# A change to a kernel

A Trainium2 kernel in raw Bass. Each change is traced through the code before it is run; then its result is given, and at the end why.

## The inputs

The reference program's inputs, by name, type and shape:

~~~text
x: float32 [4096, 256]
adj: int32 [4096, 4096]
L0_gnn_W_self: float32 [256, 256]
L0_gnn_b_self: float32 [256]
L0_gnn_W_nb: float32 [256, 256]
L0_gnn_b_nb: float32 [256]
L0_gnn_W_comb: float32 [512, 256]
L0_gnn_b_comb: float32 [256]
L0_ffn_Wg: float32 [256, 8]
L0_ffn_bg: float32 [8]
L0_ffn_W1: float32 [8, 256, 256]
L0_ffn_b1: float32 [8, 256]
L0_ffn_W2: float32 [8, 256, 256]
L0_ffn_b2: float32 [8, 256]
~~~

## The kernel

This version passes the check below. Parts that the changes do not touch are left out, as marked.

~~~python
import math
from contextlib import ExitStack
import concourse.bass as bass
from concourse import mybir
ALU = mybir.AluOpType
ACT = mybir.ActivationFunctionType
AX = mybir.AxisListType
F32 = mybir.dt.float32
F16 = mybir.dt.float16
F8 = mybir.dt.float8e4
BF16 = mybir.dt.bfloat16
I32 = mybir.dt.int32
U32 = mybir.dt.uint32
P = 128
Q = 32
G = P // Q
EPS = 1e-5
XS = 2.0 ** 11
def gnn_moe_kernel(nc, x, adj, W_self, b_self, W_nb, b_nb, W_comb, b_comb, Wg, bg, W1, b1, W2, b2, out):
    N, D = x.shape
    E, _, H = W1.shape
    NT = N // P
    B = 4
    NG = NT // B
    KT = D // P
    NQ = N // G
    TT = 2 * P
    CAP = N + TT
    ET = (2 * N + E * (TT - 1)) // TT
    EA = -(-(N - E * (TT - 1)) // TT)
    EB = ET - EA
    DUM = ET - 2 * N // TT
    ROWS = E * CAP + DUM * TT
    RW = D + 4
    TOK, EXP0, W0, DW = D, D + 1, D + 2, D + 3
    SEG = NG // 2 + 1
    RUNS = SEG * E
    def done_by(k):
        return (2 * B * P * (max(k, NG // 2 - 1) + 1) + E * (TT - 1)) // TT
    assert D == H == 2 * P and N % (G * P) == 0 and E == 8 and B == 4
    xs_dram = nc.dram_tensor("dispatched", (ROWS, RW), F32, kind="Internal").ap()
    yp_dram = nc.dram_tensor("pair_out", (2 * N, D), F32, kind="Internal").ap()
# ... lines 43 to 47 left out
    with ExitStack() as ctx:
        def sb(name, shape, dt):
            return ctx.enter_context(nc.sbuf_tensor(name, shape, dt))
        def sem(name):
            return ctx.enter_context(nc.semaphore(name))
        bank = [ctx.enter_context(nc.psum_tensor(f"bank{i}", [P, 512], F32)) for i in range(8)]
# ... lines 54 to 60 left out
        cbank = bank[1]
# ... lines 62 to 79 left out
        wg_f = sb("wg_f", [P, KT, E], F32)
# ... lines 81 to 83 left out
        bcol = sb("bcol", [P, 2, KT], F32)
# ... lines 85 to 88 left out
        ones = sb("ones", [P, P], F16)
# ... lines 90 to 134 left out
        NQT = N // TT
# ... lines 136 to 149 left out
        RY = 8
# ... lines 151 to 159 left out
        def cut_setup(n):
            cuts[0] += n
            assert cuts[0] <= 2 * E * KT * H
            return setup_mem[:, cuts[0] - n:cuts[0]]
        wraw = cut_setup(4 * KT * D).rearrange("p (w t n) -> p w t n", w=4, t=KT)
# ... lines 165 to 169 left out
        identf = cut_setup(P)
        bbig = cut_setup(2 * KT * P).rearrange("p (w t n) -> p w t n", w=2, t=KT)
        ZR = 8
        zT = cut_setup(ZR * 2 * KT * P).bitcast(F16).rearrange("p (r h q n) -> p r h q n", r=ZR, h=2, q=2 * KT)
        b2_bc = z_flat[:, :].bitcast(F32)[:, 0:E * H].rearrange("p (e n) -> p e n", e=E)
        ring = stage[:, :, :, :].rearrange("p a b c -> p (a b c)").bitcast(F32)
        def cut(n):
            cuts[1] += n
            assert cuts[1] <= 8 * NQ
            return ring[:, cuts[1] - n:cuts[1]]
        R = 8
# ... lines 181 to 189 left out
        Y = len(yin)
        late = z_lo[:, :, :].rearrange("p t n -> p (t n)").bitcast(F32)
        taken = [0]
        def cut_late(n):
            taken[0] += n
            assert taken[0] <= NT * D // 2
            return late[:, taken[0] - n:taken[0]]
# ... lines 197 to 203 left out
        passed = cut_late(2 * RUNS).rearrange("p (a r) -> p a r", a=2)
        col = cut_late(2)
        runi = cut_late(EB).bitcast(I32)
        diag = cut_late(EB).bitcast(F16).rearrange("p (a t) -> p a t", a=2)
        tabps = fold[0][:, 0:2 * EB]
        etp16 = [b_[:, :].bitcast(F16) for b_ in tps]
        mask32 = [mask[:, i].rearrange("p b j -> p (b j)").bitcast(U32).rearrange("p (b k w) -> p b k w", b=G, k=NG) for i in range(2)]
        maskT32 = [maskT[:, i].bitcast(U32).rearrange("p (k b w) -> p b k w", b=G, k=NG) for i in range(4)]
        maskT8 = [maskT[:, i].rearrange("p (k m e) -> p k m e", k=NG, e=B) for i in range(4)]
        s_w, s_small, s_bc, s_b12 = sem("weights_loaded"), sem("small_loaded"), sem("rows_of_biases_loaded"), sem("expert_biases_loaded")
        s_x = [sem("x0_loaded"), sem("x1_loaded"), sem("x2_loaded"), sem("x4_loaded"), sem("x6_loaded")]
        s_iot, s_b2 = sem("table_iotas"), sem("b2_loaded")
        s_io, s_cst, s_idt, s_pad = sem("iotas"), sem("constants"), sem("identity"), sem("pad_rows")
        s_wtp, s_wtc, s_fold, s_wfh, s_scw = (sem(n) for n in (
            "weights_transposed", "wT_copied", "weights_folded", "fold_hi", "fold_scales"))
        s_gi = sem("gather_indices")
        s_fmx, s_fmr, s_fch, s_wf, s_bb, s_cp, s_cb = (sem(n) for n in (
            "fold_max", "fold_max_sums", "fold_chain", "fold_split", "bias_spread", "const_product", "const_row"))
        s_st, s_ve, s_rs, s_nb = sem("stats_chain"), sem("variance"), sem("rstd"), sem("norm_scales")
        s_xhA, s_xhP, s_ztp, s_zth, s_ztl = (sem(n) for n in (
            "normalised_by_scalar", "normalised_by_pool", "z_transposed", "zT_hi", "zT_lo"))
        s_up, s_sp, s_uh, s_ul, s_self, s_sfc = (sem(n) for n in (
            "neighbour_product", "self_product", "neighbour_hi", "neighbour_lo", "self_copied", "self_and_const"))
        s_adj = [sem(f"adj_loaded{i}") for i in range(4)]
        s_mD, s_mA, s_T, s_mm = sem("mask_by_vector"), sem("mask_by_scalar"), sem("mask_transposed"), sem("neighbours_summed")
        s_dg, s_ts, s_x1, s_s2, s_ve2, s_rs2 = (sem(n) for n in (
            "degree_chain", "acc_read", "x1_made", "stats2_chain", "variance2", "rstd2"))
        s_xh2, s_hi2, s_lo2, s_tp2, s_xT2, s_lgp = (sem(n) for n in (
            "normalised2", "hi2", "lo2", "transposed2", "transposed2_copied", "logits_product"))
        s_lg = sem("logits")
        s_rc, s_both, s_sl, s_rkp, s_slot = (sem(n) for n in ("route_chain", "one_hots", "slot_chain", "ranks", "slots"))
        s_sc = [sem("first_half_dispatched"), sem("second_half_dispatched")]
        s_ew, s_emx, s_emr, s_ech, s_es, s_eh, s_el = (sem(n) for n in (
            "expert_weights_loaded", "expert_max", "expert_max_sums", "expert_chain", "expert_scales",
            "expert_hi", "expert_lo"))
        s_tch, s_tab, s_dum = (sem(n) for n in ("table_chain", "tables", "dummies_written"))
        s_padw, s_gap, s_pow, s_eb = sem("pads_written"), sem("logit_gaps"), sem("gap_powers"), sem("power_base")
        s_er = [sem(f"expert_rows_loaded{i}") for i in range(R)]
        s_etp, s_idc, s_exT, s_ehp, s_eg, s_ehi, s_elo, s_eyp, s_ey = (sem(n) for n in (
            "e_transposed", "e_numbers_copied", "e_transposed_copied", "e_hidden_product", "e_hidden", "e_hidden_hi", "e_hidden_lo",
            "e_out_product", "e_out"))
        s_ysc = [sem(f"outputs_scattered{i}") for i in range(RY)]
        s_padr, s_yh, s_tdg, s_tps = sem("pad_places"), sem("last_half_of_pairs_loaded"), sem("table_columns"), sem("table_spread")
        s_g2, s_gt = sem("gate_steps"), sem("outputs_weighted")
        s_yl, s_o1, s_o2, s_out = [sem(f"pairs_loaded{i}") for i in range(Y)], sem("first_added"), sem("second_added"), sem("out_written")
        class Chain:
            def __init__(self, eng, s, base):
                self.eng, self.s, self.base, self.n = eng, s, base, 0
            def __call__(self, ins):
                self.n += 1
                ins.then_inc(self.s, 1)
                self.eng.wait_ge(self.s, self.base + self.n)
        def flat(a, t):
            return a[:, at(t), :].rearrange("p o n -> p (o n)")
        def spread(a, n=B):
            return a[:, :].rearrange("p (o e) -> p o e", o=1).to_broadcast((P, n, E))
        def at(t, n=1):
            return slice(t, t + n) if isinstance(t, int) else bass.ds(t, n)
        def div(t, u, known, lag, n):
            return (known - lag) // n if known is not None else (unroll[0] // n) * kreg[0] + (u - lag) // n
        kreg, unroll = [None], [B]
        X1, NORM, LOGIT, SCORE, HOT, SLOT = 3, 4, 5, 6, 9, 11
        PT, PL, PR = 2, 3, 8
        EMAX, ESCALE, ESPLIT, PM = 3, 4, 5, 2
        GATE_STEPS = NT + SLOT - B + 1
        def steps(eng, step, peel, end, total=None, tail=0):
            run(eng, step, None, end)
        def run(eng, step, loops, end, n=B, done=0):
            for t in range(done, end):
                step(t, t, t)
        LAST_RANKS, EARLY_PE, EARLY_DVE = NT + PR - B, 1, 1
        TAB1 = EA
        def live(known, lag, total=None):
            total = NT if total is None else total
            return known is None or 0 <= known - lag < total
        def write_pad(eng, e):
            row = eng.value_load(padrow[0:1, e:e + 1], min_val=0, max_val=ROWS - TT)
            eng.dma_start(xs_dram[bass.ds(row, TT), :].rearrange("(p s) n -> p s n", s=2),
                          pad[:, :, :].to_broadcast((P, 2, RW))).then_inc(s_padw, 16)
        OWN, PAIRS, AHEAD = 2 * B, NT // 2, 5
        UNIT = 2.0 ** -19
        def z_row(t):
            return z_hi[:, at(t), 0:D].rearrange("p o d -> p (o d)")
        def pair(ps):
            return ps[:, :].rearrange("p (a d) -> p a d", a=2)
        def x_row(t):
            return rows_f[:, at(t), 0:D].rearrange("p o d -> p (o d)")
        MASKS, HELD = (0, 2, 5, 8, 11, 13), 4
        FIRST = len(MASKS)
        def load_experts(eng, held, lags, t, u, known):
            kept = {j: r for j, r in held.get("tiles", {}).items() if u > 0}
            held["tiles"] = {}
            for lag in lags:
                if live(known, lag, ET):
                    held[lag] = kept.get(u - lag)
                    if held[lag] is None:
                        held[lag] = eng.value_load(tab[0:1, 1, at(t - lag)], min_val=0, max_val=E - 1)
                    kept[u - lag] = held[lag]
            held["tiles"] = {j: r for j, r in kept.items() if j > u - max(lags)}
        XCUT = (0, 1, 2, 4, 6, NG)
        def load_x(eng, i, quadrants):
            a, b = XCUT[i:i + 2]
            for g in quadrants:
                eng.dma_start(x_sb[Q * g:Q * g + Q, B * a:B * b, :].rearrange("p (k e) d -> p k (e d)", e=B),
                              x_v[g, a:b].rearrange("k c n -> c k n")).then_inc(s_x[i], 16)
        def write_half(eng, h):
            eng.wait_ge(s_o2, NG + h)
            t = NT - B + h * B // 2
            for g in range(G):
                eng.dma_start(out_v[g, NG - 1, :, h * B // 2 * D:(h + 1) * B // 2 * D],
                              x_sb[Q * g:Q * g + Q, t:t + B // 2, :].rearrange("p e d -> p (e d)")).then_inc(s_out, 16)
        def apart(eng):
            eng.nop(nofuse=True)
        block = ctx.enter_context(nc.Block())
        @block.sync
        def _(sp):
            for w, m in enumerate((W_self, W_nb)):
                sp.dma_start(wraw[:, w], m.rearrange("(t p) n -> p t n", p=P)).then_inc(s_w, 16)
            for i in range(3):
                load_x(sp, i, (0, 1))
            sp.dma_start(wg_f[:, :, :], Wg.rearrange("(t p) n -> p t n", p=P)).then_inc(s_small, 16)
            for w, b_ in enumerate((b_self, b_nb)):
                sp.dma_start(bcol[:, w, :], b_.rearrange("(t p) -> p t", p=P), allow_slow_non_contiguous=True).then_inc(s_small, 16)
            for i in range(3, len(XCUT) - 1):
                load_x(sp, i, (0, 1))
            def load_adj(t):
                s = 2 * (t % 2)
                if t >= 2:
                    sp.wait_ge(s_mD, t - 1)
                for b in range(2):
                    for g in (0, 2, 1, 3):
                        sp.dma_start(stage[Q * g:Q * g + Q, s, b, :], adj_v[t // B, t % B, g, :, b, :]).then_inc(s_adj[s], 16)
            def load_expert(k):
                if k:
                    sp.wait_ge(s_el, 2 * k)
                for w, m in enumerate((W1, W2)):
                    sp.dma_start(wst[:, w], m[k].rearrange("(t p) n -> p t n", p=P)).then_inc(s_ew, 16)
            def write_dummy(i):
                q = E * CAP + i * TT
                sp.dma_start(xs_dram[q:q + TT, :].rearrange("(p s) n -> p s n", s=2),
                             pad[:, :, :].to_broadcast((P, 2, RW))).then_inc(s_dum, 16)
            for t in range(NT):
                load_adj(t)
                if t == 0:
                    sp.dma_start(const_bc[:, :], b_comb.rearrange("(o n) -> o n", o=1).to_broadcast((P, D))).then_inc(s_bc, 16)
                    sp.dma_start(bg_bc[:, :], bg.rearrange("(o n) -> o n", o=1).to_broadcast((P, E))).then_inc(s_bc, 16)
                if t % B == 3:
                    load_expert((t - 3) // B)
# ... lines 352 to 392 left out
            def write_out(k):
                sp.wait_ge(s_o2, k + 1)
                for g in range(G):
                    sp.dma_start(out_v[g, k], x_sb[Q * g:Q * g + Q, B * k:B * k + B, :].rearrange("p e d -> p (e d)")).then_inc(s_out, 16)
# ... lines 397 to 408 left out
        def _(pool):
# ... lines 410 to 416 left out
            gp.iota(tio[:, :], [[1, EA]], base=0, **small).then_inc(s_iot, 1)
            gp.iota(tileP[:, :], [[0, 1]], base=0, channel_multiplier=TT, allow_small_or_imprecise_dtypes=True).then_inc(s_iot, 1)
            gp.memset(ebase[:, :, :], math.e).then_inc(s_eb, 1)
            gp.iota(row32[:, :, TOK:TOK + 1], [[2 * B * P, NG], [2, B], [0, 1]], base=0, channel_multiplier=2 * B).then_inc(s_io, 1)
# ... lines 421 to 430 left out
            def rstd(k):
                pool.wait_ge(s_ve, k + 1)
                gp.tensor_tensor(rs[:, at(B * k, B)], ve[:, at(B * k, B)], mhalf[:, :], ALU.pow).then_inc(s_rs, 1)
                pool.wait_ge(s_rs, k + 1)
                gp.tensor_tensor(nbx[:, at(B * k, B)], mean[:, at(B * k, B)], rs[:, at(B * k, B)], ALU.mult).then_inc(s_nb, 1)
            def gather(t):
                s = 2 * (t % 2) + 1
                if t >= 2:
                    pool.wait_ge(s_mA, t - 1)
                for b in (2, 3):
                    gp.indirect_dma_start(
                        out=stage[:, s, b - 2, :], out_offset=None, in_=adj_q[:, :],
                        in_offset=bass.IndirectOffsetOnAxis(ap=gidx[:, 0:1], axis=0),
                        element_offset=(b * NQ + t // B * P + t % B) * N).then_inc(s_adj[s], 16)
            def dispatch(t):
                pool.wait_ge(s_lo2, t + 1)
                pool.wait_ge(s_hi2, t + 1)
                pool.wait_ge(s_slot, t // B + 1)
                for c in range(2):
                    gp.indirect_dma_start(
                        out=xs_dram[:, :], out_offset=bass.IndirectOffsetOnAxis(ap=slot[:, t, c:c + 1], axis=0),
                        in_=rows_f[:, t, :], in_offset=None).then_inc(s_sc[t // (NT // 2)], 16)
            def powers_of_e(k):
                if k == 0:
                    pool.wait_ge(s_eb, 1)
                pool.wait_ge(s_gap, k + 1)
                gp.tensor_tensor(egap[:, :, :], ebase[:, :, :], dgap[:, :, :], ALU.pow).then_inc(s_pow, 1)
            def normalise(t):
                gp.tensor_scalar(x_row(t), flat(x_sb, t), rs[:, at(t)], nbx[:, at(t)], ALU.mult, ALU.add).then_inc(s_xhP, 1)
            def self_and_const(k):
                if k == 0:
                    pool.wait_ge(s_cb, 1)
                pool.wait_ge(s_self, 2 * k + 2)
                gp.tensor_tensor(rows_f[:, at(B * k, B), 0:D], rows_f[:, at(B * k, B), 0:D],
                                 const_bc[:, :].rearrange("p (o d) -> p o d", o=1).to_broadcast((P, B, D)), ALU.add).then_inc(s_sfc, 1)
            for k in range(NG):
                rstd(k)
                if k == 1:
                    gather(0)
                if k >= OWN // B:
                    pool.wait_ge(s_nb, k + 1)
                    for t in range(B * k, B * k + B):
                        normalise(t)
                if k in (3, 5, 6):
                    gather((3, 5, 6).index(k) + 1)
            pool.dma_start(b1c[:, :, :], b1.rearrange("e (t p) -> p e t", p=P), allow_slow_non_contiguous=True).then_inc(s_b12, 16)
            self_and_const(0)
            self_and_const(1)
            gather(4)
            self_and_const(2)
            self_and_const(3)
            gather(5)
            self_and_const(4)
            self_and_const(5)
            gather(6)
            self_and_const(6)
            gather(7)
            self_and_const(7)
            LAST_POWERS = NT + X1
            sent = 0
            for s in range(GATE_STEPS + 1):
                if s > HOT and s % B == (HOT + 1) % B and (s - HOT) // B < NG - 1:
                    powers_of_e((s - HOT) // B)
                if s == LAST_POWERS:
                    powers_of_e(NG - 1)
                if 0 <= s - X1 < NT:
                    t = s - X1
                    pool.wait_ge(s_ve2, t + 1)
                    gp.tensor_tensor(rs[:, t:t + 1], ve[:, t:t + 1], mhalf[:, 0:1], ALU.pow).then_inc(s_rs2, 1)
                if PL + 2 <= s < NT:
                    pool.wait_ge(s_lgp, s - PL - 1)
                if FIRST <= s < NT - 2:
                    gather(s + 2)
                for _ in range(1 if s < NT - 2 else 2):
                    if sent < B * ((s - SLOT + (s == LAST_POWERS - 1)) // B + 1):
                        dispatch(sent)
                        sent += 1
            def scatter(t):
                a = t % RY
                pool.wait_ge(s_idc, t + 1)
                pool.wait_ge(s_gt, t + 1)
                for s in range(2):
                    gp.indirect_dma_start(
                        out=yp_dram[:, :], out_offset=bass.IndirectOffsetOnAxis(ap=enum[:, a, s:s + 1], axis=0),
                        in_=ysb[:, a, s, :], in_offset=None, bounds_check=2 * N - 1, oob_is_err=False).then_inc(s_ysc[a], 16)
# ... lines 516 to 518 left out
        def _(act):
            sc = nc.scalar
            act.dma_start(wraw[:, 2:4].rearrange("p w t n -> p (w t) n"),
                          W_comb.rearrange("(t p) n -> p t n", p=P)).then_inc(s_w, 16)
            for i in range(len(XCUT) - 1):
                load_x(act, i, (2, 3))
            act.wait_ge(s_cst, 1)
            sc.activation(unused[:, :], m100[:, :], ACT.Sigmoid)
            def masks(t, u, known):
                s = 2 * (u % 2) + 1
                act.wait_ge(s_adj[s], 32 * (div(t, u, known, 0, 2) + 1))
                if known is None or known >= 2:
                    act.wait_ge(s_T, t - 1)
                apart(act)
                sc.activation(mask[:, u % 2, 2:4, :], stage[:, s], ACT.Sigmoid, bias=m100[:, 0:1], scale=200.0,
                              saturate=False).then_inc(s_mA, 1)
            def normalise(k):
                act.wait_ge(s_nb, k + 1)
                for t in range(B * k, B * k + B):
                    sc.activation(x_row(t), flat(x_sb, t), ACT.Identity, bias=nbx[:, at(t)], scale=rs[:, at(t)]).then_inc(s_xhA, 1)
            def zt_hi(i):
                act.wait_ge(s_ztp, i + 1)
                if i >= ZR:
                    act.wait_ge(s_sp, i - ZR + 1)
                sc.copy(zT[:, i % ZR, 0].rearrange("p q n -> p (q n)"), zps[i % 3][:, :]).then_inc(s_zth, 1)
# ... lines 544 to 546 left out
            for k in range(OWN // B):
                normalise(k)
            for i in range(AHEAD - 1):
                zt_hi(i)
            act.wait_ge(s_scw, 2)
            for w in range(KT):
                sc.activation(wf[:, 0, w, :], fold[w][:, :], ACT.Copy, scale=scw[:, 0:1]).then_inc(s_wfh, 1)
            zt_hi(AHEAD - 1)
            for i in range(PAIRS):
                act.wait_ge(s_up, i + 1)
                sc.activation(z_hi[:, at(2 * i, 2), 0:D], pair(ups[i % 2]), ACT.Copy, scale=UNIT).then_inc(s_uh, 1)
                act.wait_ge(s_sp, i + 1)
                sc.activation(rows_f[:, at(2 * i, 2), 0:D], pair(sps[i % 2]), ACT.Copy, scale=scw[:, 2:3]).then_inc(s_self, 1)
                if i + AHEAD < PAIRS:
                    zt_hi(i + AHEAD)
                if i in MASKS:
                    t = MASKS.index(i)
                    masks(t, t, t)
            def main_step(t, u, known):
                if live(known, LOGIT):
                    act.wait_ge(s_tp2, t - LOGIT + 1)
                    if known is None or known - LOGIT >= 1:
                        act.wait_ge(s_lgp, t - LOGIT)
                    apart(act)
                    sc.copy(xT[:, :], tp2[:, :]).then_inc(s_xT2, 1)
                if live(known, NORM):
                    act.wait_ge(s_xh2, t - NORM + 1)
                    apart(act)
                    sc.copy(row16[:, at(t - NORM), 0:D].rearrange("p o d -> p (o d)"), xh[:, (u - NORM) % 2, :]).then_inc(s_hi2, 1)
                if live(known, 0) and known >= FIRST:
                    masks(t, u, known)
                if u % B == ESPLIT % B and live(known, ESPLIT):
                    expert_hi(div(t, u, known, ESPLIT, B))
            def expert_hi(k):
                act.wait_ge(s_es, k + 1)
                for w in range(2):
                    sc.activation(w12[:, at(k), w, 0].rearrange("p o t n -> p (o t n)"), wst[:, w].rearrange("p t n -> p (t n)"),
                                  ACT.Copy, scale=s12[:, w:w + 1]).then_inc(s_eh, 1)
            steps(act, main_step, 3, NT + LOGIT, tail=1)
            sc.activation(unused[:, :], m100[:, :], ACT.Gelu)
            def gate_rows(j):
                a = j % RY
                act.wait_ge(s_ey, j + 1)
                act.wait_ge(s_idc, j + 1)
                apart(act)
                for s in range(2):
                    last = sc.activation(ysb[:, a, s, :], ysb[:, a, s, :], ACT.Copy, scale=gate[:, a, s:s + 1])
                last.then_inc(s_gt, 1)
# ... lines 595 to 611 left out
            GATED = 2
            act.wait_ge(s_tab, 2)
            act.wait_ge(s_b12, 16)
            steps(act, expert_step, 2, ET, ET)
            for t in range(ET - GATED, ET):
# ... lines 617 to 619 left out
        def _(dve):
# ... lines 621 to 633 left out
            def powers(ch, out_, inv, mx):
                ch(v.tensor_scalar(mx, mx, 1e-30, None, ALU.max))
                ch(v.tensor_scalar(out_.bitcast(U32), mx.bitcast(U32), 0x7F800000, None, ALU.bitwise_and))
                ch(v.reciprocal(inv, out_))
            dve.wait_ge(s_io, 5)
            v.tensor_scalar(identf[:, :], diff[:, :], 0.0, None, ALU.is_equal).then_inc(s_idt, 1)
            v.tensor_scalar(ident[:, :], diff[:, :], 0.0, None, ALU.is_equal).then_inc(s_idt, 1)
            v.tensor_scalar(upper[:, :], diff[:, :], 0.0, None, ALU.is_gt).then_inc(s_idt, 1)
            v.memset(ones[:, :], 1.0).then_inc(s_idt, 1)
            v.memset(m100[:, :], -100.0).then_inc(s_cst, 1)
            v.memset(onesE[:, :], 1.0).then_inc(s_cst, 1)
# ... lines 645 to 649 left out
            v.memset(cmin[:, 0:1], 0.0).then_inc(s_cst, 1)
            def stats(k):
                if k in XCUT:
                    dve.wait_ge(s_x[XCUT.index(k)], 16 * G)
                stats_a(k)
            def masks(t, u, known):
                s = 2 * (u % 2)
                if known is None or known >= 2:
                    dve.wait_ge(s_T, t - 1)
                dve.wait_ge(s_adj[s], 128 * (div(t, u, known, 0, 2) + 1))
                apart(dve)
                v.tensor_scalar(mask[:, u % 2, 0:2, :], stage[:, s], 0.0, None, ALU.is_gt, saturate=False).then_inc(s_mD, 1)
            def mask_transpose(t, u, known):
                dve.wait_ge(s_mD, t + 1)
                dve.wait_ge(s_mA, t + 1)
                if known is None or known >= 4:
                    dve.wait_ge(s_mm, t - 3)
                v.transpose(maskT32[u % 4], mask32[u % 2]).then_inc(s_T, 1)
            def zt_lo(i):
                dve.wait_ge(s_zth, i + 1)
                v.tensor_tensor(zT[:, i % ZR, 1].rearrange("p q n -> p (q n)"), zps[i % 3][:, :],
                                zT[:, i % ZR, 0].rearrange("p q n -> p (q n)"), ALU.subtract).then_inc(s_ztl, 1)
            def fold_max(t):
                dve.wait_ge(s_fold, t + 1)
                v.tensor_reduce(fmx[:, 2 * t:2 * t + 1], fold[t][:, :], AX.X, ALU.max, apply_absolute_value=True).then_inc(s_fmx, 1)
            stats(0)
            stats(1)
            stats(2)
            dve.wait_ge(s_small, 16 * 3)
            dve.wait_ge(s_idt, 4)
            v.tensor_reduce(fmx[:, 1:2], wg_f[:, :, :].rearrange("p t n -> p (t n)"), AX.X, ALU.max, apply_absolute_value=True).then_inc(s_fmx, 1)
            for w in range(2):
                for t in range(KT):
                    v.tensor_scalar(bbig[:, w, t, :], ones[:, :], bcol[:, w, t:t + 1], None, ALU.mult).then_inc(s_bb, 1)
            fold_max(0)
            stats(3)
            fold_max(1)
            zt_lo(0)
            zt_lo(1)
            dve.wait_ge(s_fmr, 1)
            ch = Chain(dve, s_fch, 0)
            ch(v.tensor_copy(fmr[:, :], fms))
            ch(v.tensor_tensor(fmr[:, 0:1], fmr[:, 0:1], fmr[:, 2:3], ALU.max))
            powers(ch, fp2[:, :], fin[:, :], fmr[:, 0:2])
            v.tensor_scalar(scw[:, 0:2], fin[:, :], 2.0 ** 14, None, ALU.mult).then_inc(s_scw, 1)
            v.tensor_scalar(scw[:, 2:4], fp2[:, :], 2.0 ** -14 / XS, None, ALU.mult).then_inc(s_scw, 1)
            v.tensor_scalar(scw[:, 4:5], fin[:, 0:1], 2.0 ** 14 * XS * UNIT, None, ALU.mult).then_inc(s_scw, 1)
            dve.wait_ge(s_scw, 3)
            v.tensor_scalar(wg_s[:, 0], wg_f[:, :, :], scw[:, 1:2], None, ALU.mult).then_inc(s_wf, 1)
            dve.wait_ge(s_wf, 1)
            v.scalar_tensor_tensor(wg_s[:, 1], wg_f[:, :, :], scw[:, 1:2], wg_s[:, 0], ALU.mult, ALU.subtract).then_inc(s_wf, 1)
            for t in range(KT):
                dve.wait_ge(s_wfh, t + 1)
                v.scalar_tensor_tensor(wf[:, 1, t, :], fold[t][:, :], scw[:, 0:1], wf[:, 0, t, :], ALU.mult, ALU.subtract).then_inc(s_wf, 1)
            for i in range(2, AHEAD):
                zt_lo(i)
            def const_row():
                dve.wait_ge(s_bc, 32)
                dve.wait_ge(s_cp, 1)
                v.tensor_tensor(const_bc[:, :], cbank[:, 0:D], const_bc[:, :], ALU.add).then_inc(s_cb, 1)
            for i in range(PAIRS):
                if i in (0, 2, 4, 6):
                    stats(NG // 2 + i // 2)
                dve.wait_ge(s_uh, i + 1)
                v.scalar_tensor_tensor(z_lo[:, at(2 * i, 2), :], pair(ups[i % 2]), UNIT, z_hi[:, at(2 * i, 2), 0:D],
                                       ALU.mult, ALU.subtract).then_inc(s_ul, 1)
                if i + AHEAD < PAIRS:
                    zt_lo(i + AHEAD)
                if i in MASKS:
                    t = MASKS.index(i)
                    masks(t, t, t)
                    if t < HELD:
                        mask_transpose(t, t, t)
                if i == 1:
                    const_row()
            def main_step(t, u, known):
                if live(known, NORM):
                    i = t - NORM
                    dve.wait_ge(s_rs2, i + 1)
                    if known is None or known - NORM >= 2:
                        dve.wait_ge(s_hi2, i - 1)
                    v.tensor_scalar(xh[:, (u - NORM) % 2, :], flat(x_sb, i), mv2[:, (u - NORM) % 4, 0:1], rs[:, at(i)],
                                    ALU.subtract, ALU.mult).then_inc(s_xh2, 1)
                if live(known, X1):
                    j, r, p = t - X1, (u - X1) % 4, acc[(u - X1) % 2]
                    dve.wait_ge(s_mm, j + 1)
                    v.tensor_scalar(sdeg[:, r:r + 1], p[:, D:D + 1], 1.0, scw[:, 4:5], ALU.max, ALU.mult).then_inc(s_dg, 1)
                    dve.wait_ge(s_dg, 2 * j + 1)
                    v.reciprocal(rdeg[:, r:r + 1], sdeg[:, r:r + 1]).then_inc(s_dg, 1)
                    dve.wait_ge(s_sfc, j // B + 1)
                    dve.wait_ge(s_dg, 2 * j + 2)
                    v.scalar_tensor_tensor(tsum[:, r % 2, :], p[:, 0:D], rdeg[:, r:r + 1], x_row(j), ALU.mult, ALU.add).then_inc(s_ts, 1)
                    dve.wait_ge(s_ts, j + 1)
                    v.scalar_tensor_tensor(flat(x_sb, j), tsum[:, r % 2, :], 0.0, flat(x_sb, j), ALU.max, ALU.add).then_inc(s_x1, 1)
                if live(known, NORM):
                    dve.wait_ge(s_hi2, i + 1)
                    v.tensor_tensor(row16[:, at(i), D:2 * D].rearrange("p o d -> p (o d)"), xh[:, (u - NORM) % 2, :],
                                    row16[:, at(i), 0:D].rearrange("p o d -> p (o d)"), ALU.subtract).then_inc(s_lo2, 1)
                if live(known, X1):
                    dve.wait_ge(s_x1, j + 1)
                    apart(dve)
                    v.bn_stats(st6[:, r, :], flat(x_sb, j)).then_inc(s_s2, 1)
                    dve.wait_ge(s_s2, 2 * j + 1)
                    apart(dve)
                    v.bn_aggr(mv2[:, r, :], st6[:, r, :]).then_inc(s_s2, 1)
                    dve.wait_ge(s_s2, 2 * j + 2)
                    v.tensor_scalar(ve[:, at(j)], mv2[:, r, 1:2], EPS, XS ** -2, ALU.add, ALU.mult).then_inc(s_ve2, 1)
                if FIRST <= known < NT:
                    masks(t, u, known)
                if HELD <= known < NT:
                    mask_transpose(t, u, known)
                if u % B == EMAX % B and live(known, EMAX):
                    expert_max(div(t, u, known, EMAX, B))
                if u % B == ESCALE % B and live(known, ESCALE):
                    expert_scales(div(t, u, known, ESCALE, B))
                if u % B == ESPLIT % B and live(known, ESPLIT):
                    expert_lo(div(t, u, known, ESPLIT, B))
                if live(known, SCORE):
                    i = t - SCORE
                    dve.wait_ge(s_lgp, i + 1)
                    v.scalar_tensor_tensor(lg[:, (u - SCORE) % B, :], lbank[(u - SCORE) % 2][:, 0:E], scw[:, 3:4], bg_bc[:, :],
                                           ALU.mult, ALU.add).then_inc(s_lg, 1)
                if u % B == HOT % B and live(known, HOT):
                    choose(div(t, u, known, HOT, B))
                if t == NT + SLOT - 2 * B - 1:
                    slots(NG - 2)
                elif u % B == SLOT % B and live(known, SLOT) and t != NT + SLOT - 2 * B:
                    slots(div(t, u, known, SLOT, B))
                if known in (NT - 3, NT - 2, NT - 1):
                    table_early(known - NT + 3)
            def expert_max(k):
                dve.wait_ge(s_ew, 32 * (k + 1))
                dve.wait_ge(s_b12, 16)
                for w in range(2):
                    v.tensor_reduce(emx[:, w:w + 1], wst[:, w].rearrange("p t n -> p (t n)"), AX.X, ALU.max, apply_absolute_value=True)
                v.tensor_reduce(emx[:, 2:3], flat(b1c, k), AX.X, ALU.max, apply_absolute_value=True).then_inc(s_emx, 1)
            def expert_scales(k):
                dve.wait_ge(s_emr, k + 1)
                ch = Chain(dve, s_ech, 5 * k)
                v.tensor_copy(ecl[:, 0:2], emr[:, 0:2])
                ch(v.tensor_copy(ecl[:, 2:3], emr[:, 2:3]))
                ch(v.scalar_tensor_tensor(ecl[:, 2:3], emr[:, 0:1], float(D), ecl[:, 2:3], ALU.mult, ALU.add))
                powers(ch, ep2[:, :], ein[:, :], ecl[:, :])
                v.tensor_scalar(sc1[:, at(k)], ep2[:, 0:1], 2.0 ** -14 / XS, None, ALU.mult)
                v.tensor_scalar(shs[:, at(k)], ein[:, 2:3], 2.0 ** 14, None, ALU.mult)
                v.scalar_tensor_tensor(sc2[:, at(k)], ep2[:, 2:3], 2.0 ** -28, ep2[:, 1:2], ALU.mult, ALU.mult)
                v.tensor_scalar(s12[:, :], ein[:, 0:2], 2.0 ** 14, None, ALU.mult).then_inc(s_es, 1)
            def expert_lo(k):
                dve.wait_ge(s_eh, 2 * k + 2)
                for w in range(2):
                    v.scalar_tensor_tensor(w12[:, at(k), w, 1].rearrange("p o t n -> p (o t n)"),
                                           wst[:, w].rearrange("p t n -> p (t n)"), s12[:, w:w + 1],
                                           w12[:, at(k), w, 0].rearrange("p o t n -> p (o t n)"),
                                           ALU.mult, ALU.subtract).then_inc(s_el, 1)
# ... lines 804 to 827 left out
            HN = 6 + B - 1
# ... lines 829 to 847 left out
            TCH = (0, 6, 9)
# ... lines 849 to 870 left out
            LCH = 10
# ... lines 872 to 891 left out
            LATE_OPS = 11
            def table_late():
                mine = slice(EA, ET)
                dve.wait_ge(s_tps, 1)
                ch = Chain(dve, s_tch, LCH + LATE_OPS)
                ch(v.tensor_copy(runi, tabps[:, 0:EB]))
                ch(v.tensor_scalar(tab[:, 1, mine].bitcast(U32), runi.bitcast(U32), E - 1, None, ALU.bitwise_and))
                v.tensor_copy(texp[:, mine], tab[:, 1, mine])
                v.tensor_scalar(tab[:, 0, mine], tabps[:, EB:2 * EB], float(TT), None, ALU.mult).then_inc(s_tab, 2)
# ... lines 901 to 941 left out
            COMBINE = (32, 33, 35, 36, 38, 41)
            def combine(k):
                dve.wait_ge(s_yl[k % Y], 16 * (k // Y + 1))
                xk = x_sb[:, B * k:B * k + B, :]
                v.tensor_tensor(xk, xk, yin[k % Y][:, :, 0, :], ALU.add).then_inc(s_o1, 1)
                dve.wait_ge(s_o1, k + 1)
                v.tensor_tensor(xk, xk, yin[k % Y][:, :, 1, :], ALU.add).then_inc(s_o2, 1)
# ... lines 949 to 964 left out
        def _(pe):
            mm = nc.tensor.matmul
            PARTS = ((0, 0), (1, 0), (0, 1))
            pe.wait_ge(s_idt, 1)
            pe.wait_ge(s_w, 48)
            for w in range(2):
                for kt in range(KT):
                    for dt in range(KT):
                        last = nc.tensor.transpose(wps[w][:, kt * D + dt * P:kt * D + dt * P + P],
                                                   wraw[:, w, dt, kt * P:kt * P + P], identf[:, :])
                last.then_inc(s_wtp, 1)
            def fold_weights(dt):
                for w in range(2):
                    for kt in range(KT):
                        last = mm(fold[dt][:, w * D:w * D + D], wT[:, w, kt, dt * P:dt * P + P], wraw[:, 2 + w, kt, :],
                                  start=(kt == 0), stop=(kt == KT - 1))
                last.then_inc(s_fold, 1)
            def z_transpose(i):
                for t in (2 * i, 2 * i + 1):
                    if t < OWN:
                        pe.wait_ge(s_xhA, t + 1)
                    else:
                        pe.wait_ge(s_xhP, t - OWN + 1)
                if i >= 3:
                    pe.wait_ge(s_ztl, i - 2)
                apart(pe)
                for t in (0, 1):
                    for kt in range(KT):
                        q = KT * t + kt
                        last = nc.tensor.transpose(zps[i % 3][:, q * P:q * P + P], rows_f[:, 2 * i + t, kt * P:kt * P + P], identf[:, :])
                last.then_inc(s_ztp, 1)
            pe.wait_ge(s_wtc, 2)
            fold_weights(0)
            fold_weights(1)
            z_transpose(0)
            z_transpose(1)
            pe.wait_ge(s_fmx, 3)
            pe.wait_ge(s_idt, 4)
            mm(fms, ones[:, :], fmx[:, 0:3], start=True, stop=True).then_inc(s_fmr, 1)
            z_transpose(2)
            z_transpose(3)
            pe.wait_ge(s_bb, 2 * KT)
            pe.wait_ge(s_scw, 1)
            for w in range(2):
                for kt in range(KT):
                    last = mm(cbank[:, 0:D], bbig[:, w, kt, :], wraw[:, 2 + w, kt, :],
                              start=(w + kt == 0), stop=(w + kt == KT))
            last.then_inc(s_cp, 1)
            z_transpose(4)
            def neighbours(u, half, first):
                n = NT // 2
                for i in range(n * half, n * half + n):
                    if first:
                        pe.wait_ge(s_ul, i // 2 + 1)
                    a = maskT8[u % 4][:, i // B, :, i % B]
                    mm(acc[u % 2][:, 0:D + 1], a, z_hi[:, i, :], start=(i == 0), stop=False)
                    last = mm(acc[u % 2][:, 0:D], a, z_lo[:, i, :], start=False, stop=(i == NT - 1))
                return last
            def product(out_, lhs, w, first, final):
                n = 0
                for xp, wp in PARTS:
                    for kt in range(KT):
                        last = mm(out_, lhs(xp * KT + kt), w(wp, kt), start=(first and n == 0), stop=(final and n == 3 * KT - 1))
                        n += 1
                return last
            def ranks(t, u, known):
                if u % B == PR % B and live(known, PR):
                    k = div(t, u, known, PR, B)
                    pe.wait_ge(s_both, k + 1)
                    mm(rbank[:, 0:B * E], upper[:, :], both[:, :, :].rearrange("p b e -> p (b e)"), start=True, stop=False)
                    mm(rbank[:, 0:B * E], ones[:, :], base[:, 0:B, :].rearrange("p b e -> p (b e)"), start=False, stop=True)
                    mm(tbank, ones[:, :], base[:, B, :], start=True, stop=True).then_inc(s_rkp, 1)
            def main_step(t, u, known):
                if live(known, 0):
                    pe.wait_ge(s_T, t + 1)
                    if known is None or known >= 2:
                        pe.wait_ge(s_ts, t - 1)
                    apart(pe)
                    neighbours(u, 0, known == 0)
                if u % B == PM and PM <= known < NT + PM:
                    k = div(t, u, known, PM, B)
                    pe.wait_ge(s_emx, k + 1)
                    mm(emr, ones[:, :], emx[:, 0:3], start=True, stop=True).then_inc(s_emr, 1)
                if live(known, 0):
                    neighbours(u, 1, known == 0).then_inc(s_mm, 1)
                if t >= NT:
                    ranks(t, u, known)
                if live(known, PT):
                    j = t - PT
                    pe.wait_ge(s_lo2, j + 1)
                    if known is None or known - PT >= 1:
                        pe.wait_ge(s_xT2, j)
                    apart(pe)
                    for q in range(2 * KT):
                        last = nc.tensor.transpose(tp2[:, q * P:q * P + P],
                                                   row16[:, at(j), q * P:q * P + P].rearrange("p o d -> p (o d)"), ident[:, :])
                    last.then_inc(s_tp2, 1)
                if live(known, PL):
                    j = t - PL
                    pe.wait_ge(s_xT2, j + 1)
                    if known is None or known - PL >= 2:
                        pe.wait_ge(s_lg, j - 1)
                    product(lbank[(u - PL) % 2][:, 0:E], lambda q: xT[:, q * P:q * P + P], lambda wp, kt: wg_s[:, wp, kt, :],
                            True, True).then_inc(s_lgp, 1)
                if t < NT:
                    ranks(t, u, known)
            pe.wait_ge(s_wf, KT + 2)
            for i in range(PAIRS):
                pe.wait_ge(s_ztl, i + 1)
                if i >= 2:
                    pe.wait_ge(s_ul, i - 1)
                    pe.wait_ge(s_self, i - 1)
                for ps, cols, done in ((ups[i % 2], slice(D, 2 * D), s_up), (sps[i % 2], slice(0, D), s_sp)):
                    for t in range(2):
                        last = product(ps[:, t * D:t * D + D], lambda q: zT[:, i % ZR, q // KT, t * KT + q % KT, :],
                                       lambda wp, kt: wf[:, wp, kt, cols], True, True)
                    last.then_inc(done, 1)
                if i + AHEAD < PAIRS:
                    z_transpose(i + AHEAD)
            pe.wait_ge(s_cst, 6)
            steps(pe, main_step, 3, LAST_RANKS)
            expert_of = {}
            def expert_step(t, u, known):
                if known == TAB1:
                    pe.wait_ge(s_tab, 4)
                if known == 1:
                    pe.wait_ge(s_lg, NT - 1)
                if known == 2:
                    pe.wait_ge(s_slot, NG)
                load_experts(pe, expert_of, (1, 2), t, u, known)
                if live(known, 0, ET):
                    a = u % R
                    pe.wait_ge(s_er[a], 16 * (div(t, u, known, 0, R) + 1))
# ... lines 1098 to 1101 left out
                    last.then_inc(s_etp, 1)
                if live(known, 1, ET):
                    j, r = t - 1, (u - 1) % 2
                    pe.wait_ge(s_exT, j + 1)
                    ex = expert_of[1]
                    for h in range(KT):
                        n = 0
                        for xp, wp in PARTS:
                            for kt in range(KT):
                                w = w12[:, bass.ds(ex, 1), 0, wp, kt, h * P:h * P + P].rearrange("p o n -> p (o n)")
                                last = mm(hps[2 * r + h][:, 0:TT], w, exT[:, r, (xp * KT + kt) * TT:(xp * KT + kt + 1) * TT],
                                          start=(n == 0), stop=(n == 3 * KT - 1))
                                n += 1
                        last.then_inc(s_ehp, 1)
                if known == 1:
                    pe.wait_ge(s_tdg, 1)
                    mm(tabps, ones[:, :], diag[:, :, :].rearrange("p a t -> p (a t)"), start=True, stop=True).then_inc(s_tps, 1)
                if known == 2:
                    pe.wait_ge(s_tab, 4)
                if live(known, 2, ET):
                    j, r = t - 2, (u - 2) % 2
                    ex = expert_of[2]
# ... lines 1124 to 1141 left out
_INS = ['x', 'adj', 'L0_gnn_W_self', 'L0_gnn_b_self', 'L0_gnn_W_nb', 'L0_gnn_b_nb', 'L0_gnn_W_comb', 'L0_gnn_b_comb',
        'L0_ffn_Wg', 'L0_ffn_bg', 'L0_ffn_W1', 'L0_ffn_b1', 'L0_ffn_W2', 'L0_ffn_b2']
def kernel(**inputs):
# ... lines 1145 to 1150 left out
    for name in _INS:
        a = _np.ascontiguousarray(inputs[name])
        arrays[f"in_{name}_dram"] = a
        args.append(nc.dram_tensor(f"in_{name}_dram", a.shape, _mybir.dt.from_np(a.dtype), kind="ExternalInput").ap())
    args.append(nc.dram_tensor("out_0_dram", inputs['x'].shape, _mybir.dt.float32, kind="ExternalOutput").ap())
# ... lines 1156 to 1159 left out
~~~

## The check

Each version is built for the chip and then run in the instruction-level simulator with its race detector on. The run must end, and the outputs must be finite and agree with the reference within bounds. A version can fail by a data race, a semaphore race, a deadlock, NaN or inf, wrong values, a read of memory that it has not written, or a refusal by the build. The simulator fills memory that was never written with NaN and refuses most reads of bytes that still belong to an earlier tile.

## Change 1, to the kernel above

~~~diff
--- before.py
+++ after.py
@@ -210,7 +210,7 @@
         mask32 = [mask[:, i].rearrange("p b j -> p (b j)").bitcast(U32).rearrange("p (b k w) -> p b k w", b=G, k=NG) for i in range(2)]
         maskT32 = [maskT[:, i].bitcast(U32).rearrange("p (k b w) -> p b k w", b=G, k=NG) for i in range(4)]
         maskT8 = [maskT[:, i].rearrange("p (k m e) -> p k m e", k=NG, e=B) for i in range(4)]
-        s_w, s_small, s_bc, s_b12 = sem("weights_loaded"), sem("small_loaded"), sem("rows_of_biases_loaded"), sem("expert_biases_loaded")
+        s_w, s_small, s_bcol, s_bc, s_b12 = sem("weights_loaded"), sem("small_loaded"), sem("bias_columns_loaded"), sem("rows_of_biases_loaded"), sem("expert_biases_loaded")
         s_x = [sem("x0_loaded"), sem("x1_loaded"), sem("x2_loaded"), sem("x4_loaded"), sem("x6_loaded")]
         s_iot, s_b2 = sem("table_iotas"), sem("b2_loaded")
         s_io, s_cst, s_idt, s_pad = sem("iotas"), sem("constants"), sem("identity"), sem("pad_rows")
@@ -288,8 +288,8 @@
             return ps[:, :].rearrange("p (a d) -> p a d", a=2)
         def x_row(t):
             return rows_f[:, at(t), 0:D].rearrange("p o d -> p (o d)")
-        MASKS, HELD = (0, 2, 5, 8, 11, 13), 4
-        FIRST = len(MASKS)
+        MASKS, HELD, MADE = (3, 5, 7, 9, 11, 13), 4, 2
+        STATS = {0: 4, 1: 5, 2: 6, 4: 7}
         def load_experts(eng, held, lags, t, u, known):
             kept = {j: r for j, r in held.get("tiles", {}).items() if u > 0}
             held["tiles"] = {}
@@ -319,13 +319,12 @@
         def _(sp):
             for w, m in enumerate((W_self, W_nb)):
                 sp.dma_start(wraw[:, w], m.rearrange("(t p) n -> p t n", p=P)).then_inc(s_w, 16)
-            for i in range(3):
+            load_x(sp, 0, (0, 1))
+            sp.dma_start(wg_f[:, :, :], Wg.rearrange("(t p) n -> p t n", p=P)).then_inc(s_small, 16)
+            for i in range(1, len(XCUT) - 1):
                 load_x(sp, i, (0, 1))
-            sp.dma_start(wg_f[:, :, :], Wg.rearrange("(t p) n -> p t n", p=P)).then_inc(s_small, 16)
             for w, b_ in enumerate((b_self, b_nb)):
-                sp.dma_start(bcol[:, w, :], b_.rearrange("(t p) -> p t", p=P), allow_slow_non_contiguous=True).then_inc(s_small, 16)
-            for i in range(3, len(XCUT) - 1):
-                load_x(sp, i, (0, 1))
+                sp.dma_start(bcol[:, w, :], b_.rearrange("(t p) -> p t", p=P), allow_slow_non_contiguous=True).then_inc(s_bcol, 16)
             def load_adj(t):
                 s = 2 * (t % 2)
                 if t >= 2:
@@ -471,20 +470,20 @@
                     pool.wait_ge(s_nb, k + 1)
                     for t in range(B * k, B * k + B):
                         normalise(t)
-                if k in (3, 5, 6):
-                    gather((3, 5, 6).index(k) + 1)
+                if k in (3, 6, 7):
+                    gather((3, 6, 7).index(k) + 1)
             pool.dma_start(b1c[:, :, :], b1.rearrange("e (t p) -> p e t", p=P), allow_slow_non_contiguous=True).then_inc(s_b12, 16)
             self_and_const(0)
+            gather(4)
             self_and_const(1)
-            gather(4)
             self_and_const(2)
+            gather(5)
             self_and_const(3)
-            gather(5)
+            gather(6)
             self_and_const(4)
             self_and_const(5)
-            gather(6)
+            gather(7)
             self_and_const(6)
-            gather(7)
             self_and_const(7)
             LAST_POWERS = NT + X1
             sent = 0
@@ -499,9 +498,9 @@
                     gp.tensor_tensor(rs[:, t:t + 1], ve[:, t:t + 1], mhalf[:, 0:1], ALU.pow).then_inc(s_rs2, 1)
                 if PL + 2 <= s < NT:
                     pool.wait_ge(s_lgp, s - PL - 1)
-                if FIRST <= s < NT - 2:
-                    gather(s + 2)
-                for _ in range(1 if s < NT - 2 else 2):
+                if HELD <= s < NT - 2 - MADE:
+                    gather(s + 2 + MADE)
+                for _ in range(1 if s < NT - 2 - MADE else 2):
                     if sent < B * ((s - SLOT + (s == LAST_POWERS - 1)) // B + 1):
                         dispatch(sent)
                         sent += 1
@@ -573,8 +572,8 @@
                     act.wait_ge(s_xh2, t - NORM + 1)
                     apart(act)
                     sc.copy(row16[:, at(t - NORM), 0:D].rearrange("p o d -> p (o d)"), xh[:, (u - NORM) % 2, :]).then_inc(s_hi2, 1)
-                if live(known, 0) and known >= FIRST:
-                    masks(t, u, known)
+                if HELD <= known < NT - MADE:
+                    masks(t + MADE, u + MADE, known + MADE)
                 if u % B == ESPLIT % B and live(known, ESPLIT):
                     expert_hi(div(t, u, known, ESPLIT, B))
             def expert_hi(k):
@@ -675,17 +674,11 @@
             stats(0)
             stats(1)
             stats(2)
-            dve.wait_ge(s_small, 16 * 3)
-            dve.wait_ge(s_idt, 4)
+            fold_max(0)
+            dve.wait_ge(s_small, 16)
             v.tensor_reduce(fmx[:, 1:2], wg_f[:, :, :].rearrange("p t n -> p (t n)"), AX.X, ALU.max, apply_absolute_value=True).then_inc(s_fmx, 1)
-            for w in range(2):
-                for t in range(KT):
-                    v.tensor_scalar(bbig[:, w, t, :], ones[:, :], bcol[:, w, t:t + 1], None, ALU.mult).then_inc(s_bb, 1)
-            fold_max(0)
-            stats(3)
             fold_max(1)
             zt_lo(0)
-            zt_lo(1)
             dve.wait_ge(s_fmr, 1)
             ch = Chain(dve, s_fch, 0)
             ch(v.tensor_copy(fmr[:, :], fms))
@@ -694,6 +687,7 @@
             v.tensor_scalar(scw[:, 0:2], fin[:, :], 2.0 ** 14, None, ALU.mult).then_inc(s_scw, 1)
             v.tensor_scalar(scw[:, 2:4], fp2[:, :], 2.0 ** -14 / XS, None, ALU.mult).then_inc(s_scw, 1)
             v.tensor_scalar(scw[:, 4:5], fin[:, 0:1], 2.0 ** 14 * XS * UNIT, None, ALU.mult).then_inc(s_scw, 1)
+            zt_lo(1)
             dve.wait_ge(s_scw, 3)
             v.tensor_scalar(wg_s[:, 0], wg_f[:, :, :], scw[:, 1:2], None, ALU.mult).then_inc(s_wf, 1)
             dve.wait_ge(s_wf, 1)
@@ -701,15 +695,22 @@
             for t in range(KT):
                 dve.wait_ge(s_wfh, t + 1)
                 v.scalar_tensor_tensor(wf[:, 1, t, :], fold[t][:, :], scw[:, 0:1], wf[:, 0, t, :], ALU.mult, ALU.subtract).then_inc(s_wf, 1)
+            dve.wait_ge(s_idt, 4)
             for i in range(2, AHEAD):
                 zt_lo(i)
+            stats(3)
+            def biases():
+                dve.wait_ge(s_bcol, 32)
+                for w in range(2):
+                    for t in range(KT):
+                        v.tensor_scalar(bbig[:, w, t, :], ones[:, :], bcol[:, w, t:t + 1], None, ALU.mult).then_inc(s_bb, 1)
             def const_row():
                 dve.wait_ge(s_bc, 32)
                 dve.wait_ge(s_cp, 1)
                 v.tensor_tensor(const_bc[:, :], cbank[:, 0:D], const_bc[:, :], ALU.add).then_inc(s_cb, 1)
             for i in range(PAIRS):
-                if i in (0, 2, 4, 6):
-                    stats(NG // 2 + i // 2)
+                if i in STATS:
+                    stats(STATS[i])
                 dve.wait_ge(s_uh, i + 1)
                 v.scalar_tensor_tensor(z_lo[:, at(2 * i, 2), :], pair(ups[i % 2]), UNIT, z_hi[:, at(2 * i, 2), 0:D],
                                        ALU.mult, ALU.subtract).then_inc(s_ul, 1)
@@ -717,10 +718,12 @@
                     zt_lo(i + AHEAD)
                 if i in MASKS:
                     t = MASKS.index(i)
+                    if 0 < t <= HELD:
+                        mask_transpose(t - 1, t - 1, t - 1)
                     masks(t, t, t)
-                    if t < HELD:
-                        mask_transpose(t, t, t)
                 if i == 1:
+                    biases()
+                if i == 4:
                     const_row()
             def main_step(t, u, known):
                 if live(known, NORM):
@@ -754,10 +757,10 @@
                     v.bn_aggr(mv2[:, r, :], st6[:, r, :]).then_inc(s_s2, 1)
                     dve.wait_ge(s_s2, 2 * j + 2)
                     v.tensor_scalar(ve[:, at(j)], mv2[:, r, 1:2], EPS, XS ** -2, ALU.add, ALU.mult).then_inc(s_ve2, 1)
-                if FIRST <= known < NT:
-                    masks(t, u, known)
                 if HELD <= known < NT:
                     mask_transpose(t, u, known)
+                if HELD <= known < NT - MADE:
+                    masks(t + MADE, u + MADE, known + MADE)
                 if u % B == EMAX % B and live(known, EMAX):
                     expert_max(div(t, u, known, EMAX, B))
                 if u % B == ESCALE % B and live(known, ESCALE):
@@ -996,21 +999,20 @@
             pe.wait_ge(s_wtc, 2)
             fold_weights(0)
             fold_weights(1)
-            z_transpose(0)
-            z_transpose(1)
+            for i in range(3):
+                z_transpose(i)
             pe.wait_ge(s_fmx, 3)
             pe.wait_ge(s_idt, 4)
             mm(fms, ones[:, :], fmx[:, 0:3], start=True, stop=True).then_inc(s_fmr, 1)
-            z_transpose(2)
-            z_transpose(3)
-            pe.wait_ge(s_bb, 2 * KT)
-            pe.wait_ge(s_scw, 1)
-            for w in range(2):
-                for kt in range(KT):
-                    last = mm(cbank[:, 0:D], bbig[:, w, kt, :], wraw[:, 2 + w, kt, :],
-                              start=(w + kt == 0), stop=(w + kt == KT))
-            last.then_inc(s_cp, 1)
-            z_transpose(4)
+            for i in range(3, AHEAD):
+                z_transpose(i)
+            def const_product():
+                pe.wait_ge(s_bb, 2 * KT)
+                for w in range(2):
+                    for kt in range(KT):
+                        last = mm(cbank[:, 0:D], bbig[:, w, kt, :], wraw[:, 2 + w, kt, :],
+                                  start=(w + kt == 0), stop=(w + kt == KT))
+                last.then_inc(s_cp, 1)
             def neighbours(u, half, first):
                 n = NT // 2
                 for i in range(n * half, n * half + n):
@@ -1081,6 +1083,8 @@
                     last.then_inc(done, 1)
                 if i + AHEAD < PAIRS:
                     z_transpose(i + AHEAD)
+                if i == 3:
+                    const_product()
             pe.wait_ge(s_cst, 6)
             steps(pe, main_step, 3, LAST_RANKS)
             expert_of = {}
~~~

### Trace

1. The hunks, in order.
- Semaphores: `s_bcol` is added.
- Constants: `MASKS` becomes (3,5,7,9,11,13), `MADE` = 2 and `STATS` are new, `FIRST` goes.
- SP: x loads and Wg are reordered; `bcol` loads count on `s_bcol`.
- Pool: gathers 2..7 move; the loop issues `gather(s + 4)` for s = 4..27, and double dispatch starts at s = 28.
- ACT and DVE main steps: masks run two tiles ahead, on DVE after `mask_transpose`.
- DVE prelude: `fold_max(0)`, `zt_lo(1)`, `stats(3)` and the `s_idt` wait move; `biases()` goes to i = 1, `const_row()` to i = 4, transposes trail by one mask.
- PE: `z_transpose(2)` goes before `fms`; `const_product()` moves to after i = 3 without its `s_scw` wait.

2. Small loads. `s_small` now gets 16 from Wg alone, and DVE waits 16 before reading `wg_f`. `bcol` is read only in `biases()`, after `s_bcol` 32, the full count of its two DMAs. `ones` is read there after `dve.wait_ge(s_idt, 4)`, which still precedes the pair loop. x parts keep one semaphore each, and `stats(3)` needs part 2..4, already waited for at k = 2. Closed.

3. Does the prelude deadlock? PE does `z_transpose(0..2)`; none waits for `s_ztl`, since i < 3. These need `s_xhA` 6, from stats 0 and 1. PE then waits `s_fmx` 3. DVE gives these three from fold_max(0), Wg and fold_max(1), with no dependence on `fms`. DVE's `zt_lo(0)` needs `s_zth` 1, which is available. `fms` then raises `s_fmr`. PE's `z_transpose(3)` needs `s_ztl` 1 (done). `z_transpose(4)` needs `s_ztl` 2, from `zt_lo(1)` after the third scw operation, and `s_xhP` 2, from `stats(2)`. ACT does `zt_hi(0..3)`, then needs `s_scw` 2, produced by DVE without ACT's later work. DVE next waits `s_wfh` and then zth 3..5. `stats(3)` comes last, and nothing before it needs group 3. No cycle.

4. Can `fms` now overwrite something because z_transpose(2) runs first? The bank definitions are left out. In the old order z_transpose(2) followed `fms` with no wait for its reader, so a shared bank would already have been unordered there. In the new order zps[0] to zps[2] are all live while `fms` is written. Those three banks and `fms` had concurrent lifetimes before as well, as zps[2] was written while `fms` was unread. The order is therefore immaterial to these banks.

5. Is the missing `s_scw` wait a race on bank[1]? If `fms` lies in `cbank`, its reader is `ch(v.tensor_copy(fmr...))`, awaited on DVE through `s_fch`. PE passes `pe.wait_ge(s_wf, KT + 2)` before the loop, and those wf increments come after that chain. `s_bb` 4 is later still. The ordering stands on these two waits.

6. Is `cbank` free at i = 3? Previously it was written before the loop and read at DVE i = 1, while PE could write ups[1], sps[1] and zps banks without any `s_cb` wait. It must be disjoint from all seven. After the loop, any acc or other use comes after PE's `s_ul` 14 (i = 15), which DVE raises well after `const_row` at i = 4. `const_row` waits `s_cp`, an engine-attached increment on the last matmul. `bbig` and `wraw` are cut from `setup_mem` separately from `zT`; the next visible writer of w12 is `expert_hi(0)` at ACT step 5, far later.

7. Cycle through the constants? DVE i = 1 does `biases()`; PE i = 3 needs `s_bb` 4. DVE i = 2, 3 need PE products 2, 3, both before `const_product`. DVE i = 4 needs `s_uh` 5, then `s_cp`; PE i = 4 follows const_product and needs `s_ul` 3. It flows.

8. Pool in the preamble. k = 6: stats(6) is at DVE i = 2; `gather(2)` waits `s_mA` 1, from ACT i = 3. ACT i = 3 needs `zt_hi(8)`, rows 16, 17, group 4, already normalised. k = 7: stats(7) is at DVE i = 4, before its `s_uh` wait; `gather(3)` waits `s_mA` 2 at ACT i = 5, which needs rows 20, 21, group 5. Rows of group 7 are first needed by `z_transpose(14)` at PE i = 9. `gather(4)` needs mA 3 (i = 7) and `s_cb`; gather(5) mA 4 (i = 9) with s_self 6; gather(6) mA 5 (i = 11) with s_self 8; gather(7) mA 6 (i = 13) with s_self 12. Masks(4) at i = 11 needs gather(4), and masks(5) at i = 13 needs gather(5), each issued from earlier events.

9. Mask slots in the preamble. Index 1 (i = 5): transpose(0), masks(1). Index 2: transpose(1), masks(2) after `s_T` 1. Index 4 (i = 11): transpose(3) needs mA 4 from i = 9, then masks(4) after `s_T` 3. Index 5: no transpose; masks(5) needs `s_T` 4, reached at i = 11. ACT's same masks need the same `s_T` values. After the loop mask[0] holds tile 4 and mask[1] tile 5, while maskT holds 0..3.

10. Main step 4. DVE: `mask_transpose(4)` waits mD 5, mA 5, `s_mm` 1; then masks(6) waits `s_T` 5 and overwrites mask[0] only after that transpose completed. ACT masks(6) waits the same 5. `s_adj[1]` needs 32*(6//2+1) = 128: gathers 0, 2, 4, 6. `s_adj[0]` needs 512 from SP loads 0, 2, 4, 6; load 6 waits mD 5. Each later load waits for the earlier mask, so two DMA batches never share a count in flight.

11. Pool step s: `gather(s+4)` waits `s_mA` s+3, that is masks(s+2) at ACT step s. ACT step s needs `s_T` s+1 from DVE step s and gather(s+2), issued at Pool s-2. Pool's lgp wait at s = 5 is 1: PE step 3, needing xT2 from ACT step 5, after ACT step 4's masks(6), whose gather is long issued. Middle, s = 15: gather(19) waits mA 18, ACT step 15 uses gather(17) from s = 13. Last: s = 27 gives gather(31); masks(31) runs at step 29 = NT-3. Counts come to 6 + 26 = 32.

12. SP against experts, the tightest new place: `load_expert(1)` follows `load_adj(7)` and waits `s_el` 2, from DVE step 5. DVE step 5 first runs masks(7), whose load is already issued; masks(8), at step 6, needs load 8, after it. In general expert_lo(k-1) is at step 4k+1, which needs masks(4k+3), exactly the load before `load_expert(k)`. ACT `expert_hi(k-1)` at step 4k+1 needs the same tile's gather. PE step 4k+2 waits emx(k) of DVE step 4k+3, which needs mm 4k+1, load 4k+5 (mD 4k+4) and mA 4k+4 only. No cycle, with no spare tile.

13. Dispatch: s = 11..27 sends at most 17, and s = 28 has bound 20, covered by slots(4) at DVE step 27. At s = 31 the bound is 24 with slots(5) at step 31; by s = 40 all 32 go. Pool has already issued that step's rs2. The bodies of `slots`, `choose`, `stats_a` and `table_early` are left out; their call order is unchanged.

14. No fault follows from the printed lines. The riskiest new access is the write of mask[u % 2] two tiles ahead, closed by `wait_ge(s_T, t - 1)` on both engines; next comes the `load_expert` queue order, closed by step 12. The forecast is a pass.

Verdict before the run: it passes the check (chance of passing: 88 in 100).

### Result

The version passed the check. It also gave the right result on a Trainium2 chip.

## Why change 1 passed

A near version failed with a semaphore race:

~~~text
SemaphoreRace: DVE (I-4495) waits for semaphore $102 rows_of_biases_loaded >= 32, which can be met by SP (I-65) (incremented it to 16), SP (I-66) (incremented it to 32) and also by SP (I-75) (incremented it to 48), SP (I-76) (incremented it to 64): on hardware the wait may pass after either.
~~~

From that version to this one:

~~~diff
--- before.py
+++ after.py
@@ -211,5 +211,5 @@
         maskT32 = [maskT[:, i].bitcast(U32).rearrange("p (k b w) -> p b k w", b=G, k=NG) for i in range(4)]
         maskT8 = [maskT[:, i].rearrange("p (k m e) -> p k m e", k=NG, e=B) for i in range(4)]
-        s_w, s_small, s_bc, s_b12 = sem("weights_loaded"), sem("small_loaded"), sem("rows_of_biases_loaded"), sem("expert_biases_loaded")
+        s_w, s_small, s_bcol, s_bc, s_b12 = sem("weights_loaded"), sem("small_loaded"), sem("bias_columns_loaded"), sem("rows_of_biases_loaded"), sem("expert_biases_loaded")
         s_x = [sem("x0_loaded"), sem("x1_loaded"), sem("x2_loaded"), sem("x4_loaded"), sem("x6_loaded")]
         s_iot, s_b2 = sem("table_iotas"), sem("b2_loaded")
@@ -325,5 +325,5 @@
                 load_x(sp, i, (0, 1))
             for w, b_ in enumerate((b_self, b_nb)):
-                sp.dma_start(bcol[:, w, :], b_.rearrange("(t p) -> p t", p=P), allow_slow_non_contiguous=True).then_inc(s_bc, 16)
+                sp.dma_start(bcol[:, w, :], b_.rearrange("(t p) -> p t", p=P), allow_slow_non_contiguous=True).then_inc(s_bcol, 16)
             def load_adj(t):
                 s = 2 * (t % 2)
@@ -701,10 +701,10 @@
             stats(3)
             def biases():
-                dve.wait_ge(s_bc, 32)
+                dve.wait_ge(s_bcol, 32)
                 for w in range(2):
                     for t in range(KT):
                         v.tensor_scalar(bbig[:, w, t, :], ones[:, :], bcol[:, w, t:t + 1], None, ALU.mult).then_inc(s_bb, 1)
             def const_row():
-                dve.wait_ge(s_bc, 64)
+                dve.wait_ge(s_bc, 32)
                 dve.wait_ge(s_cp, 1)
                 v.tensor_tensor(const_bc[:, :], cbank[:, 0:D], const_bc[:, :], ALU.add).then_inc(s_cb, 1)
~~~

The easiest place to break is the count that guards the bias columns. This change moves the `bcol` loads behind the x loads and moves their reader into `biases()`. Both loads now end in `.then_inc(s_bcol, 16)`, and `dve.wait_ge(s_bcol, 32)` is their full total, so only those two DMAs can meet it. `const_row()` likewise waits for `s_bc` 32, the total of the `const_bc` and `bg_bc` loads.

The near version put all four DMAs on `s_bc`, with `biases()` waiting for 32 and `const_row()` for 64. The message says that DVE (I-4495), waiting for `rows_of_biases_loaded` >= 32, can be met by SP (I-65) and (I-66), and also by SP (I-75) and (I-76). In SP's order the first two are the `bcol` loads and the last two the row loads; the eight DMAs of `load_adj(0)` lie between them. No wait separates the two pairs on SP.

The rule comes from the message and from the Trainium skill's DMA page: DMAs finish independently, and engine completions of a later DMA can fill the count while an earlier one has not landed. Stale `bcol` data on a chip is therefore possible; no chip run of that version is shown. The kernel before the change was protected by counting `wg_f` and both `bcol` loads on `s_small` and waiting for the full `16 * 3`.

The trace in hindsight. The forecast was right. Step 2 decided it: `s_bcol` 32 is "the full count of its two DMAs". It did not spell out that the `s_bc` total stays 32.

Step 12 is false in "mA 4k+4 only": `expert_max(k)` also has `dve.wait_ge(s_ew, 32 * (k + 1))`, and that DVE step also waits on `s_rs2` and `s_sfc`. The load on `s_ew` needs `s_el` 2k, raised at DVE step 4k+1, so no cycle follows.

Step 11's "issued at Pool s-2" fails for s = 4 and 5: gathers 6 and 7 are issued before the loop.

The bank placements in steps 4 to 6 rest on left-out definitions and an inference; step 13 names left-out bodies. The pass settles those doubts for the checker, and the correct chip result agrees.

To carry over. When DMA loads are moved and their waits split, total every increment on each semaphore and require that each increment a wait does not count is ordered after that wait or after the increments it counts. Loads awaited at different points need separate semaphores unless each wait takes the full total of the shared one or a wait orders the later ones after the earlier count.
